# A change to a kernel

A Trainium2 kernel in raw Bass. Each change is traced through the code before it is run; then its result is given, and at the end why.

## The inputs

The reference program's inputs, by name, type and shape:

~~~text
x: float32 [8, 56, 128]
ctx_1024: float32 [8, 1500, 128]
L0_xattn_sa_ln_g: float32 [128]
L0_xattn_sa_ln_b: float32 [128]
L0_xattn_sa_in_w: float32 [384, 128]
L0_xattn_sa_in_b: float32 [384]
L0_xattn_sa_out_w: float32 [128, 128]
L0_xattn_sa_out_b: float32 [128]
L0_xattn_ca_q_ln_g: float32 [128]
L0_xattn_ca_q_ln_b: float32 [128]
L0_xattn_ca_kv_ln_g: float32 [128]
L0_xattn_ca_kv_ln_b: float32 [128]
L0_xattn_ca_in_w: float32 [384, 128]
L0_xattn_ca_in_b: float32 [384]
L0_xattn_ca_out_w: float32 [128, 128]
L0_xattn_ca_out_b: float32 [128]
L0_xattn_moe_ln_g: float32 [128]
L0_xattn_moe_ln_b: float32 [128]
L0_xattn_router_w: float32 [8, 128]
L0_xattn_router_b: float32 [8]
L0_xattn_e_fc1_w: float32 [8, 512, 128]
L0_xattn_e_fc1_b: float32 [8, 512]
L0_xattn_e_fc2_w: float32 [8, 128, 512]
L0_xattn_e_fc2_b: float32 [8, 128]
L1_xattn_Wq: float32 [128, 128]
L1_xattn_bq: float32 [128]
L1_xattn_Wk: float32 [128, 128]
L1_xattn_bk: float32 [128]
L1_xattn_Wv: float32 [128, 128]
L1_xattn_bv: float32 [128]
L1_xattn_Wo: float32 [128, 128]
L1_xattn_bo: float32 [128]
L1_xattn_ln_gamma: float32 [128]
L1_xattn_ln_beta: float32 [128]
~~~

## The kernel

This version passes the check below. Parts that the changes do not touch are left out, as marked.

~~~python
from contextlib import ExitStack
import numpy as np
import concourse.bass as bass
from concourse import mybir
ALU = mybir.AluOpType
ACT = mybir.ActivationFunctionType
AX = mybir.AxisListType
F32 = mybir.dt.float32
BF16 = mybir.dt.bfloat16
B, L, D, T = 8, 56, 128, 1500
H, DH = 16, 8
E, DFF = 8, 512
EPS = 1e-5
N = B * L
TT, TP = 4, 112
PAIRS = H // 2
PR = 2 * DH
K_PART = (0, 0, 0, 1, 1, 2)
Q_PART = (0, 1, 2, 0, 1, 0)
TERMS = len(K_PART)
SROWS = TERMS * PR
MROWS = 2
KROWS = SROWS + MROWS
PC = 2 * L
KC = 125
NCH = T // KC
STEPS = NCH
HSTEP = STEPS // 2
TPAD = KC * (NCH - 1) + 128
THIRD = T // 3
CPT = NCH // 3
VW = 9
VCOLS = 160
SCALE = float(DH) ** -0.5
TILES = PAIRS * 3
CPE = DFF // D
WB = 3
N_LN = 5
RB0, TRI0 = 3 * D, 3 * D + E
K_STEP, BACK_STEP, V_STEP, FORTH_STEP, CTX_STEP = 0, 3, 4, 7, STEPS - 3
Q2_STEP, Q1_STEP = 1, 10
START_TILES = 18
def spread_tiles(own, per):
    tiles = [(0, j) for j in range(TILES - own, TILES)] + [(1, j) for j in range(TILES)]
    assert sum(per) == len(tiles)
    return [tiles[sum(per[:k]):sum(per[:k + 1])] for k in range(STEPS)]
STEP_TILES = spread_tiles(0, (3, 3, 3, 2, 2, 2, 2, 2, 1, 1, 2, 1))
OWN_MX_STEP, NEXT_MX_STEP = 1, 6
FIRST_TILES = spread_tiles(TILES - START_TILES, (3, 3, 3, 3, 2, 2, 2, 3, 2, 2, 2, 3))
FIRST_OWN_MX_STEP, FIRST_NEXT_MX_STEP = 3, 8
SA_STEPS = B + 4
SA_PIECES = {1: (("t", 0, 0), ("t", 0, 1)), 2: (("t", 0, 2), ("k", 0, 0)), 3: (("k", 0, 1), ("k", 0, 2)),
             5: (("t", 1, 0),), 6: (("t", 1, 1),), 7: (("t", 1, 2),)}
class Unit:
    def __init__(self, s, it, c):
        self.s, self.it, self.c = s, it, c
        self.par = c % 2
        self.u = c if it is None else it * 2 + c
    def __add__(self, d):
        return Unit(self.s, self.it, self.c + d)
    def exists(self):
        return self.it is not None or 0 <= self.c < B
    def first(self):
        return self.it is None and self.c == 0
    def tiles(self, k):
        if not (self + 1).exists():
            return []
        return FIRST_TILES[k] if self.first() else STEP_TILES[k]
    def mx_steps(self):
        return (FIRST_OWN_MX_STEP, FIRST_NEXT_MX_STEP) if self.first() else (OWN_MX_STEP, NEXT_MX_STEP)
    def count(self, per, off):
        base = (B * self.s + self.c) * per + off
        return base if self.it is None else self.it * (2 * per) + base
    def pass_par_count(self, per, off):
        base = self.c // 2 * per + off
        return base if self.it is None else self.it * per + base
    def par_count(self, per, off):
        base = (B // 2 * self.s + self.c // 2) * per + off
        return base if self.it is None else self.it * per + base
def wait(eng, sem, value):
    if not isinstance(value, int) or value > 0:
        eng.wait_ge(sem, value)
def run_windows(eng, s, window):
    window(Unit(s, None, 0))
    with eng.Fori(0, 2) as it:
        window(Unit(s, it, 1))
        window(Unit(s, it, 2))
    for u in range(5, B):
        window(Unit(s, None, u))
def build_kernel(nc, x_in, ctx_in, ctxT_in, watt_in, vec_in, rows_in, rwT_in, w1T_in, w2T_in, b2_in,
                 ident_in, mask_in, out):
    with ExitStack() as ctx:
        def sb(name, shape, dt=F32):
            return ctx.enter_context(nc.sbuf_tensor(name, shape, dt))
        def sem(name):
            return ctx.enter_context(nc.semaphore(name))
        ST = ctx.enter_context(nc.psum_tensor("ST", [128, 2, 2, 512], F32))
        SM = ctx.enter_context(nc.psum_tensor("SM", [128, 2, 512], F32))
        PO = ctx.enter_context(nc.psum_tensor("PO", [128, 512], F32))
        MI = ctx.enter_context(nc.psum_tensor("MI", [128, 512], F32))
        MX = [ST[0:MROWS * 4, k % 2, 0, 4 * PC:4 * PC + L].bitcast(BF16) for k in (NEXT_MX_STEP, OWN_MX_STEP)]
        OT = ST[:, FORTH_STEP % 2, 1, 4 * PC:4 * PC + L]
# ... lines 103 to 108 left out
        b2 = sb("b2", [E, 128])
        xt = sb("xt", [TP, TT, D])
        xn = sb("xn", [TP, TT, D])
        hT = sb("hT", [128, N])
        xstat = sb("xstat", [TP, TT, 6])
        xmv = sb("xmv", [TP, TT, 2])
        xvar = sb("xvar", [TP, TT])
        xrstd = sb("xrstd", [TP, TT])
        half_neg = sb("half_neg", [128, 16])
        ones_rows = sb("ones_rows", [MROWS, TPAD], BF16)
        ones_row = sb("ones_row", [1, TP])
        qf = sb("qf", [128, N])
        qr = sb("qr", [128, N])
        qsplit = sb("qsplit", [128, 3, N], BF16)
        qall = sb("qall", [SROWS, PAIRS, N], BF16)
        qst = [sb(f"qst{i}", [KROWS, PAIRS, PC], BF16) for i in range(2)]
        kf = sb("kf", [128, T])
        kr = sb("kr", [128, T])
        ksplit = [sb(f"ksplit{i}", [128, 3, T], BF16) for i in range(2)]
# ... lines 128 to 135 left out
        PT = sb("PT", [128, 2, 2, 4 * PC])
# ... lines 137 to 154 left out
        thr = sb("thr", [128, 2, 4])
        lg = sb("lg", [TP, TT, E])
        cmp = qbd[0:TP].rearrange("p s h q -> p (s h q)")[:, 0:2 * TT * E * E].rearrange(
            "p (s t e f) -> p s t e f", s=2, t=TT, e=E)
        rank = sb("rank", [TP, TT, E])
        top = sb("top", [TP, 3, TT])
        gates = sb("gates", [TP, TT, E])
        gT = sb("gT", [E, N])
        moe = sb("moe", [128, 4 * DFF + CPE * N])
        w1s = [moe[:, DFF * i:DFF * (i + 1)] for i in range(2)]
        w2s = [moe[:, DFF * (2 + i):DFF * (3 + i)].rearrange("f (c d) -> f c d", d=D) for i in range(2)]
        h1 = moe[:, 4 * DFF:].rearrange("f (c n) -> f c n", c=CPE)
        K_BANKS = (MI, ST[:, 0, 0], ST[:, 0, 1])
        def tile_bank(j, banks):
            if j % banks < banks - 2:
                return ST[0:PC, 1, j % banks, 0:THIRD]
            return SM[0:PC, j % 2, 0:THIRD]
        def bias_q(layer):
            return vec[:, WB * layer:WB * layer + 1]
        def bias_k(layer):
            return vec[:, WB * layer + 1:WB * layer + 2]
        def bias_v(layer):
            return vec[:, WB * layer + 2:WB * layer + 3]
        def ln_vec(n, which):
            at = 3 * WB + 2 * n + which
            return vec[:, at:at + 1]
        LN_SA, LN_CAQ, LN_CAKV, LN_MOE, LN_L1 = range(N_LN)
        X_LN = (LN_SA, LN_CAQ, LN_MOE, LN_L1)
# ... lines 183 to 203 left out
        wabs_ready, gam_full, gam_ready, thr_ready, tern1, tern2, tern3, wq_ready = (
            sem("wabs_ready"), sem("gam_full"), sem("gam_ready"), sem("thr_ready"), sem("tern1"), sem("tern2"),
            sem("tern3"), sem("wq_ready"))
# ... lines 207 to 219 left out
        rt_full, lg_ready, cmp_ready, rank_ready, top_ready, gexp_in, gexp_done, gate_step, gates_ready = (
            sem("rt_full"), sem("lg_ready"), sem("cmp_ready"), sem("rank_ready"), sem("top_ready"),
            sem("gexp_in"), sem("gexp_done"), sem("gate_step"), sem("gates_ready"))
        gt_full, gT_ready, b2_full, b2_added = sem("gt_full"), sem("gT_ready"), sem("b2_full"), sem("b2_added")
        fc1_full, gelu_done, fc2_step, expert_added = (
            sem("fc1_full"), sem("gelu_done"), sem("fc2_step"), sem("expert_added"))
# ... lines 226 to 228 left out
        def _(sp):
# ... lines 230 to 233 left out
            def load_ctx(n):
                if n.it is not None or n.c >= 2:
                    sp.wait_ge(xt_full, (n + -2).count(3, 3))
                src = ctx_in[bass.ds(n.u, 1)].rearrange("a (p c) d -> (a p) c d", c=NCH)
                sp.dma_start(cx[n.par][:], src).then_inc(ld_ctx[n.par], 16)
            def load_xT(n):
                sp.wait_ge(vp_full, (n + -2).count(3, 3))
                src = ctxT_in[bass.ds(n.u, 1)].rearrange("a d t -> (a d) t")
                sp.dma_start(xT[n.par][:], src).then_inc(ld_xT[n.par], 16)
# ... lines 243 to 248 left out
            def load_expert(e, j):
                sp.dma_start(w1s[j], w1T_in[bass.ds(e, 1)].rearrange("a i f -> (a i) f")).then_inc(ld_exp[j], 16)
                sp.dma_start(w2s[j], w2T_in[bass.ds(e, 1)].rearrange("a f c d -> (a f) c d")).then_inc(ld_exp[j], 16)
            def load_qall(n):
                sp.wait_ge(qsplit_ready, n + 1)
                for t in range(TERMS):
                    sp.dma_start(qall[t * PR:(t + 1) * PR], qsplit[:, Q_PART[t], :]).then_inc(qall_loaded, 16)
            sp.wait_ge(padded, 1)
            for stack in kst:
                width = stack.shape[2]
                sp.dma_start(stack[SROWS:KROWS], ones_rows[:, 0:width].unsqueeze(1).broadcast_to(
                    [MROWS, PAIRS, width])).then_inc(ld_ones, 16)
            def restack(n, half):
                split = n.count(3, 3) if n.it is None else sp.to_reg(n.count(3, 3))
                if n.s or n.it is not None or n.c >= 2:
                    sp.wait_ge(st_full, (n + -2).count(STEPS, HSTEP * (half + 1)))
                sp.wait_ge(k3_done, split)
                for t in range(TERMS):
                    sp.dma_start(kst[n.par][t * PR:(t + 1) * PR, 4 * half:4 * half + 4, 0:T],
                                 ksplit[n.par][64 * half:64 * half + 64, K_PART[t], :]
                                 ).then_inc(kst_loaded[half][n.par], 16)
            def shift(n, half):
                sp.wait_ge(mx_evac, n.count(2, half + 1))
                sp.dma_start(qst[n.par][SROWS:KROWS, 4 * half:4 * half + 4, :], mrow[:, half, :]
                             ).then_inc(shift_loaded[half][n.par], 16)
            def window(n):
                if n.s == 0 and (n + 3).exists():
                    load_ctx(n + 3)
                if (n + 1).exists():
                    restack(n + 1, 1)
                shift(n, 1)
                if (n + 2).exists():
                    restack(n + 2, 0)
                if (n + 1).exists():
                    shift(n + 1, 0)
                if n.s == 1 and (n + 3).exists():
                    load_xT(n + 3)
            u0, u1 = Unit(0, None, 0), Unit(0, None, 1)
            load_ctx(Unit(0, None, 2))
            restack(u0, 0)
            restack(u0, 1)
            load_expert(0, 0)
            load_expert(1, 1)
            load_qall(0)
            restack(u1, 0)
            shift(u0, 0)
            run_windows(sp, 0, window)
            v0 = Unit(1, None, 0)
            load_xT(v0)
            load_xT(v0 + 1)
            restack(v0, 0)
            restack(v0, 1)
            sp.wait_ge(fc2_step, CPE)
            load_expert(2, 0)
            sp.wait_ge(fc2_step, 2 * CPE)
            load_expert(3, 1)
            with sp.Fori(1, 3) as it:
                for j in range(2):
                    sp.wait_ge(fc2_step, it * (2 * CPE) + (j + 1) * CPE)
                    load_expert(it * 2 + (j + 2), j)
            load_qall(1)
            load_xT(v0 + 2)
            restack(v0 + 1, 0)
            shift(v0, 0)
            run_windows(sp, 1, window)
            sp.wait_ge(x_added, 3)
            sp.dma_start(out.rearrange("(t p) d -> p t d", p=TP), xt[:]).then_inc(stored, 16)
            sp.wait_ge(stored, 16)
        @block.gpsimd
        def _(pool):
            nc.gpsimd.memset(half_neg[:], -0.5)
            nc.gpsimd.memset(mean_w[:], 1.0 / (D * D))
            nc.gpsimd.memset(ones_rows[:], 1.0)
            nc.gpsimd.memset(ones_row[:], 1.0)
            for s in range(2):
                last = nc.gpsimd.memset(kst[s][0:SROWS, :, T:TPAD], 0.0)
            last.then_inc(padded, 1)
            def spread_q(b):
                pool.wait_ge(sa_q, 1)
                wait(pool, sa_sm_full, b - 1)
                nc.gpsimd.tensor_tensor(
                    qbd[:, b % 2], q_sa[:, L * b:L * (b + 1)].unsqueeze(1).broadcast_to([128, H, L]),
                    mask[:, 0:H].unsqueeze(2).broadcast_to([128, H, L]), ALU.mult).then_inc(sa_qbd, 1)
            def token_rstd(n):
                pool.wait_ge(xvar_ready, n + 1)
                nc.gpsimd.tensor_tensor(xrstd[:], xvar[:], half_neg[0:TP, 0:TT], ALU.pow).then_inc(xrstd_ready, 1)
            def ctx_rstd(n):
                pool.wait_ge(cvar_ready, n.count(1, 1))
                nc.gpsimd.tensor_tensor(crstd[:], cvar[:], half_neg[0:KC, 0:NCH], ALU.pow).then_inc(crstd_ready, 1)
            def k_rest(n, i):
                wait(pool, k3_done, n.count(3, i - 2))
                pool.wait_ge(k_evac, n.count(6, 2 * i + 2))
                c = slice(THIRD * i, THIRD * (i + 1))
                nc.gpsimd.tensor_tensor(kr[:, c], kf[:, c], ksplit[n.par][:, 0, c], ALU.subtract).then_inc(kr_done, 1)
            def k_third_part(n, i):
                pool.wait_ge(k2_done, n.count(3, i + 1))
                c = slice(THIRD * i, THIRD * (i + 1))
                nc.gpsimd.tensor_tensor(ksplit[n.par][:, 2, c], kr[:, c], ksplit[n.par][:, 1, c],
                                        ALU.subtract).then_inc(k3_done, 1)
            def k_parts(n, ln_unit):
                k_rest(n, 0)
                k_rest(n, 1)
                k_third_part(n, 0)
                k_rest(n, 2)
                k_third_part(n, 1)
                k_third_part(n, 2)
                if ln_unit is not None:
                    ctx_rstd(ln_unit)
            def window(n):
                ln_unit = n + 3 if n.s == 0 and (n + 3).exists() else None
                if (n + 2).exists():
                    k_parts(n + 2, ln_unit)
            pool.wait_ge(padded, 1)
            token_rstd(0)
            u0, u1 = Unit(0, None, 0), Unit(0, None, 1)
            pool.wait_ge(ld_mask, 16)
            spread_q(0)
            spread_q(1)
            for i in range(SA_STEPS):
# ... lines 368 to 375 left out
                for kind, unit, third in SA_PIECES.get(i - 1, ()):
                    if kind == "k":
                        k_rest(u0, third)
                for kind, unit, third in SA_PIECES.get(i - 3, ()):
                    if kind == "k":
                        k_third_part(u0, third)
            token_rstd(1)
            k_parts(u1, None)
            run_windows(pool, 0, window)
            token_rstd(2)
            v0 = Unit(1, None, 0)
            k_parts(v0, None)
            token_rstd(3)
            k_parts(v0 + 1, None)
            run_windows(pool, 1, window)
        @block.scalar
        def _(act):
            def evac_sa_v():
                for i in range(2):
                    act.wait_ge(sa_vp_full, i + 1)
                    if i == 0:
                        act.wait_ge(v_ones, 1)
                    dst = vaug_sa[:, 4 * i:4 * i + 4, 0:H * VW].rearrange("k b (h c) -> k b h c", c=VW)[:, :, :, 0:DH]
                    nc.scalar.activation(dst, ST[0:L, 0, i].rearrange("k (b h c) -> k b h c", b=4, c=DH),
                                         ACT.Copy).then_inc(sa_v_evac, 1)
            def evac_xT(n, thirds=range(3)):
                for i in thirds:
                    act.wait_ge(xt_full, n.count(3, i + 1))
                    if i == 0 and (n.it is not None or n.c >= 2):
                        act.wait_ge(vp_full, (n + -2).count(3, 3))
                    nc.scalar.activation(xT[n.par][:, THIRD * i:THIRD * (i + 1)], MI[:, 0:THIRD], ACT.Identity,
                                         bias=ln_vec(LN_CAKV, 1), scale=ln_vec(LN_CAKV, 0)).then_inc(xt_evac, 1)
            def evac_k(n, i, bank=MI):
                act.wait_ge(kp_full, n.count(3, i + 1))
                if i == 0:
                    for half in range(2):
                        wait(act, kst_loaded[half][n.par], n.par_count(16 * TERMS, 0))
                wait(act, kr_done, n.count(3, i - 2))
                c = slice(THIRD * i, THIRD * (i + 1))
                nc.scalar.activation(kf[:, c], bank[:, 0:THIRD], ACT.Identity, bias=bias_k(n.s + 1)).then_inc(k_evac, 1)
                nc.scalar.activation(ksplit[n.par][:, 0, c], bank[:, 0:THIRD], ACT.Identity,
                                     bias=bias_k(n.s + 1)).then_inc(k_evac, 1)
            def evac_v(n, i):
                act.wait_ge(vp_full, n.count(3, i + 1))
                if i == 0:
                    if n.s == 0 and n.it is None and n.c < 2:
                        act.wait_ge(v_ones, 1)
                    else:
                        act.wait_ge(pv_done, (n + -2).count(STEPS, STEPS))
                dst = vaug[n.par][:, CPT * i:CPT * (i + 1), 0:H * VW].rearrange(
                    "k b (h c) -> k b h c", c=VW)[:, :, :, 0:DH]
                nc.scalar.activation(dst, MI[0:KC, :].rearrange("k (b h c) -> k b h c", b=CPT, c=DH),
                                     ACT.Copy).then_inc(v_evac, 1)
            def evac_mx(n, half):
                act.wait_ge(mx_full, n.count(2, half + 1))
                prev = n + -1
                if n.s or n.it is not None or n.c >= 1:
                    act.wait_ge(shift_loaded[half][prev.par], prev.par_count(16, 16))
                nc.scalar.activation(mrow[:, half, :], MX[half], ACT.Copy
                                     ).then_inc(mx_evac, 1)
            def exp_step(n, k):
                act.wait_ge(st_full, n.count(STEPS, k + 1))
                wait(act, pv_done, n.count(STEPS, k - 1))
                nc.scalar.activation(PT[:, k % 2], ST[:, k % 2, :, 0:4 * PC], ACT.Exp, scale=SCALE
                                     ).then_inc(exp_done, 1)
            def evac_po(n):
                act.wait_ge(pv_done, n.count(STEPS, STEPS))
                nc.scalar.activation(po[:], PO[:, 0:2 * PC], ACT.Copy).then_inc(po_evac, 1)
            def evac_on(n):
                act.wait_ge(ld_vec, 16)
                act.wait_ge(ont_full, n.count(1, 1))
                nc.scalar.activation(attnT[:, bass.ds(n.u * L, L)], OT, ACT.Identity,
                                     bias=bias_v(n.s + 1)).then_inc(ont_evac, 1)
# ... lines 449 to 466 left out
            def start_pass(s):
                first = Unit(s, None, 0)
                for i in range(3):
                    evac_v(first, i)
                if s == 0:
                    evac_xT(first + 2, (0, 1))
                evac_mx(first, 0)
                if s == 0:
                    evac_xT(first + 2, (2,))
            def finish_pass(s):
                last = Unit(s, None, B - 1)
                evac_po(last)
                evac_on(last)
# ... lines 480 to 486 left out
            def evac_piece(kind, unit, third):
                n = Unit(0, None, unit)
                if kind == "t":
                    evac_xT(n, (third,))
                else:
                    evac_k(n, third)
            for i in range(SA_STEPS):
# ... lines 494 to 501 left out
                if 0 <= i - 1 < B:
                    b = i - 1
                    act.wait_ge(sa_tp_full, b + 1)
                    wait(act, sa_pv, b - 1)
                    nc.scalar.activation(PT[0:L, b % 2], ST[0:L, b % 2, :, 0:4 * PC], ACT.Copy).then_inc(sa_pt, 1)
                if i < B:
                    act.wait_ge(sa_sub, i + 1)
                    nc.scalar.activation(p_sa[:, i % 2], p_sa[:, i % 2], ACT.Exp, scale=SCALE).then_inc(sa_exp, 1)
                if 0 <= i - 2 < B:
                    b = i - 2
# ... lines 512 to 515 left out
                    evac_piece(*pieces[1])
            for i in range(3):
                evac_k(u1, i, K_BANKS[i])
            start_pass(0)
            run_windows(act, 0, window)
            finish_pass(0)
            v0 = Unit(1, None, 0)
            for i in range(3):
                evac_k(v0, i, K_BANKS[i])
            act.wait_ge(gexp_in, 1)
            nc.scalar.activation(gates[:], lg[:], ACT.Exp).then_inc(gexp_done, 1)
            def gelus(it):
                for i in range(2 * CPE):
                    act.wait_ge(ld_vec, 16)
                    act.wait_ge(fc1_full, it * (2 * CPE) + (i + 1))
                    if not isinstance(it, int) or i >= CPE:
                        act.wait_ge(fc2_step, it * (2 * CPE) + (i + 1 - CPE))
                    c = i % CPE
                    nc.scalar.activation(h1[:, c], ST[:, c // 2, c % 2, 0:N], ACT.Gelu,
                                         bias=vec[:, bass.ds(it * (2 * CPE) + (B1_AT + i), 1)]).then_inc(gelu_done, 1)
            gelus(0)
            with act.Fori(1, E // 2) as it:
# ... lines 538 to 544 left out
        def _(dve):
            def token_ln(n):
                if n == 0:
                    dve.wait_ge(ld_x, 32)
                elif n == 3:
                    dve.wait_ge(expert_added, E)
                else:
                    dve.wait_ge(x_added, n)
                for t in range(TT):
                    last = nc.vector.bn_stats(xstat[:, t], xt[:, t])
                last.then_inc(xstat_ready, 1)
                dve.wait_ge(xstat_ready, n + 1)
                for t in range(TT):
                    last = nc.vector.bn_aggr(xmv[:, t], xstat[:, t])
                last.then_inc(xmv_ready, 1)
                dve.wait_ge(xmv_ready, n + 1)
                nc.vector.tensor_scalar(xvar[:], xmv[:, :, 1], EPS, None, ALU.add).then_inc(xvar_ready, 1)
                dve.wait_ge(xrstd_ready, n + 1)
                for t in range(TT):
                    last = nc.vector.tensor_scalar(xn[:, t], xt[:, t], xmv[:, t, 0:1], xrstd[:, t:t + 1],
                                                   ALU.subtract, ALU.mult)
                last.then_inc(xn_ready, 1)
            def token_gain(n):
                dve.wait_ge(lnt_full, n + 1)
                if n == 0:
                    dve.wait_ge(ld_vec, 16)
                nc.vector.tensor_scalar(hT[:], SM[:, 0, 0:N], ln_vec(X_LN[n], 0), ln_vec(X_LN[n], 1),
                                        ALU.mult, ALU.add).then_inc(hT_ready, 1)
# ... lines 573 to 585 left out
            def ctx_stats(n, chunks):
                if chunks[0] == 0:
                    dve.wait_ge(ld_ctx[n.par], n.par_count(16, 16))
                for c in chunks:
                    last = nc.vector.bn_stats(cstat[:, c], cx[n.par][:, c])
                if chunks[-1] == NCH - 1:
                    last.then_inc(cstat_ready, 1)
            def ctx_aggregate(n):
                for c in range(NCH):
                    last = nc.vector.bn_aggr(cmv[:, c], cstat[:, c])
                last.then_inc(cmv_ready, 1)
                dve.wait_ge(cmv_ready, n.count(1, 1))
                nc.vector.tensor_scalar(cvar[:], cmv[:, :, 1], EPS, None, ALU.add).then_inc(cvar_ready, 1)
            def ctx_normalise(n, thirds=range(3)):
                dve.wait_ge(crstd_ready, n.count(1, 1))
                for i in thirds:
                    for c in range(CPT * i, CPT * (i + 1)):
                        last = nc.vector.tensor_scalar(cx[n.par][:, c], cx[n.par][:, c], cmv[:, c, 0:1],
                                                       crstd[:, c:c + 1], ALU.subtract, ALU.mult)
                    last.then_inc(cn_ready, 1)
            def k_second_part(n, i):
                dve.wait_ge(kr_done, n.count(3, i + 1))
                c = slice(THIRD * i, THIRD * (i + 1))
                nc.vector.tensor_copy(ksplit[n.par][:, 1, c], kr[:, c]).then_inc(k2_done, 1)
            def reduce_tile(n, j, banks=2):
                dve.wait_ge(sm_full, n.count(TILES, j + 1))
                nc.vector.tensor_reduce(mxp[:, j // 3, j % 3:j % 3 + 1], tile_bank(j, banks), AX.X,
                                        ALU.max).then_inc(sm_red, 1)
            def max_parts(n, half):
                dve.wait_ge(sm_red, n.count(TILES, TILES // 2 * (half + 1)))
                nc.vector.tensor_reduce(nmx[:], mxp[:, 4 * half:4 * half + 4], AX.X, ALU.max, negate=True
                                        ).then_inc(nmx_ready, 1)
                wait(dve, mx_full, n.count(2, half))
                dve.wait_ge(nmx_ready, n.count(2, half + 1))
                nc.vector.tensor_copy(mparts[:, 0], nmx[:]).then_inc(m1_ready, 1)
                dve.wait_ge(m1_ready, n.count(2, half + 1))
                nc.vector.tensor_tensor(mparts[:, 1], nmx[:], mparts[:, 0], ALU.subtract).then_inc(mparts_ready, 1)
            def place_q(n, half):
                if n.it is None and n.c == 0 and half == 0:
                    dve.wait_ge(qall_loaded, 16 * TERMS * (n.s + 1))
                if n.s or n.it is not None or n.c >= 2:
                    dve.wait_ge(st_full, (n + -2).count(STEPS, HSTEP * (half + 1)))
                pairs = slice(4 * half, 4 * half + 4)
                for hh in range(2):
                    last = nc.vector.tensor_scalar(
                        qst[n.par][0:SROWS, pairs, L * hh:L * (hh + 1)], qall[:, pairs, bass.ds(n.u * L, L)],
                        mask[0:SROWS, H + hh:H + hh + 1], None, ALU.mult)
                last.then_inc(qst_ready, 1)
            def normalise(bank, full, rden_sem, done, full_at, rden_at, par):
                dve.wait_ge(full, full_at)
                heads = bank[0:L].rearrange("q (h x) -> q h x", x=32)
                nc.vector.reciprocal(rden[:], heads[:, :, DH]).then_inc(rden_sem, 1)
                dve.wait_ge(rden_sem, rden_at)
                nc.vector.tensor_tensor(on[:, par], heads[:, :, 0:DH],
                                        rden[:].unsqueeze(2).broadcast_to([L, H, DH]), ALU.mult).then_inc(done, 1)
            def normalise_unit(n):
                normalise(MI, pot_full, rden_ready, norm_done, n.count(1, 1), n.count(1, 1), n.par)
            def add_projection(n):
                dve.wait_ge(op_full, n + 1)
                nc.vector.tensor_tensor(xt[:], xt[:], PO[0:TP, :].rearrange("p (t d) -> p t d", t=TT), ALU.add
                                        ).then_inc(x_added, 1)
            def window(n):
# ... lines 648 to 651 left out
                for k in range(STEPS):
                    tiles = n.tiles(k)
                    if tiles:
                        if k == 5 and ln_unit is not None:
                            dve.wait_ge(cstat_ready, ln_unit.count(1, 1))
                        reduce_tile(n + tiles[0][0], tiles[0][1])
                        if k == 0 and not n.first():
# ... lines 659 to 691 left out
            dve.wait_ge(sa_qp_full, 1)
            nc.vector.tensor_scalar(q_sa[:], MI[:, 0:N], bias_q(0), None, ALU.add).then_inc(sa_q, 1)
            dve.wait_ge(cstat_ready, u0.count(1, 1))
            ctx_aggregate(u0)
            nc.vector.tensor_reduce(wabs[:], watt[:, 2], AX.X, ALU.add, apply_absolute_value=True
                                    ).then_inc(wabs_ready, 1)
            for i in range(SA_STEPS):
# ... lines 699 to 713 left out
                if i == 0:
                    dve.wait_ge(gam_full, 1)
                    nc.vector.tensor_copy(gam[:], MI[:, 0:4]).then_inc(gam_ready, 1)
                    ctx_normalise(u0, (0, 1))
                if i == 1:
                    ctx_normalise(u0, (2,))
                    ctx_stats(u1, every)
                if i == 2:
                    dve.wait_ge(cstat_ready, u1.count(1, 1))
                    ctx_aggregate(u1)
                if i == 4:
# ... lines 725 to 729 left out
                if i == 7:
                    dve.wait_ge(cstat_ready, (u0 + 2).count(1, 1))
                    ctx_aggregate(u0 + 2)
                if i in (9, 10, 11):
# ... lines 734 to 753 left out
            dve.wait_ge(tern3, 1)
            nc.vector.tensor_tensor(watt[:, 2], watt[:, 2], wt[:, 1], ALU.add).then_inc(wq_ready, 1)
            def start_pass(s):
                first = Unit(s, None, 0)
                place_q(first, 0)
                place_q(first, 1)
                for j in range(START_TILES):
                    reduce_tile(first, j, banks=4)
                    if j == START_TILES - 2:
                        place_q(first + 1, 0)
                    if j in (1, 4, 7):
                        k_second_part(first + 1, j // 3)
                    if j == TILES // 2 - 1:
                        max_parts(first, 0)
            def finish_pass(s):
                normalise_unit(Unit(s, None, B - 1))
                add_projection(s + 1)
            start_pass(0)
            run_windows(dve, 0, window)
            finish_pass(0)
            v0 = Unit(1, None, 0)
            token_ln(2)
            token_gain(2)
            dve.wait_ge(ld_rows, 48)
            dve.wait_ge(rt_full, 1)
            rb = rows[:, RB0:RB0 + E].unsqueeze(1).broadcast_to([TP, TT, E])
            nc.vector.tensor_tensor(lg[:], SM[0:TP, 1, 0:TT * E].rearrange("p (t e) -> p t e", t=TT), rb, ALU.add
                                    ).then_inc(lg_ready, 1)
            dve.wait_ge(lg_ready, 1)
            mine = lg[:].unsqueeze(3).broadcast_to([TP, TT, E, E])
            other = lg[:].unsqueeze(2).broadcast_to([TP, TT, E, E])
            tri = rows[:, TRI0:TRI0 + E * E].unsqueeze(1).broadcast_to([TP, TT, E * E])
            nc.vector.tensor_tensor(cmp[:, 0], other, mine, ALU.is_gt)
            nc.vector.tensor_tensor(cmp[:, 1], other, mine, ALU.is_equal)
            nc.vector.tensor_reduce(top[:, 0], lg[:], AX.X, ALU.max).then_inc(cmp_ready, 1)
            dve.wait_ge(cmp_ready, 1)
            eq = cmp[:, 1].rearrange("p t e f -> p t (e f)")
# ... lines 791 to 796 left out
            nc.vector.tensor_tensor(lg[:], lg[:], top[:, 0].unsqueeze(2).broadcast_to([TP, TT, E]), ALU.subtract
                                    ).then_inc(gexp_in, 1)
            dve.wait_ge(gexp_in, 1)
            nc.vector.tensor_scalar(rank[:], rank[:], 1.5, None, ALU.is_lt).then_inc(rank_ready, 1)
            dve.wait_ge(gexp_done, 1)
            dve.wait_ge(rank_ready, 1)
            nc.vector.tensor_tensor(gates[:], gates[:], rank[:], ALU.mult).then_inc(gate_step, 1)
            dve.wait_ge(gate_step, 1)
            nc.vector.tensor_reduce(top[:, 1], gates[:], AX.X, ALU.add).then_inc(gate_step, 1)
            dve.wait_ge(gate_step, 2)
            nc.vector.reciprocal(top[:, 2], top[:, 1]).then_inc(gate_step, 1)
            dve.wait_ge(gate_step, 3)
            nc.vector.tensor_tensor(gates[:], gates[:], top[:, 2].unsqueeze(2).broadcast_to([TP, TT, E]), ALU.mult
                                    ).then_inc(gates_ready, 1)
            for i in range(3):
                k_second_part(v0, i)
            def add_experts(it):
                for j in range(2):
                    dve.wait_ge(fc2_step, it * (2 * CPE) + (j + 1) * CPE)
                    wait(dve, expert_added, it * 2 + j)
                    for t in range(TT):
                        last = nc.vector.scalar_tensor_tensor(
                            out=xt[:, t], in0=SM[0:TP, j, D * t:D * (t + 1)], scalar=gates[:, t, bass.ds(it * 2 + j, 1)],
                            in1=xt[:, t], op0=ALU.mult, op1=ALU.add)
                    last.then_inc(expert_added, 1)
            add_experts(0)
            dve.wait_ge(gt_full, 1)
            nc.vector.tensor_copy(gT[:], MI[0:E, 0:N]).then_inc(gT_ready, 1)
            dve.wait_ge(b2_full, 1)
            dve.wait_ge(expert_added, 2)
            nc.vector.tensor_tensor(xt[:], xt[:], MI[0:TP, :].rearrange("p (t d) -> p t d", t=TT), ALU.add
                                    ).then_inc(b2_added, 1)
            dve.wait_ge(b2_added, 1)
            with dve.Fori(1, E // 2) as it:
                add_experts(it)
# ... lines 832 to 838 left out
        def _(pe):
            mm = nc.tensor.matmul
            def misc_free(prev):
                if prev is not None:
                    pe.wait_ge(*prev)
            def transpose_tokens(n):
                pe.wait_ge(xn_ready, n + 1)
                for t in range(TT):
                    last = nc.tensor.transpose(SM[:, 0, TP * t:TP * (t + 1)], xn[:, t], ident[0:TP, 0:TP])
                last.then_inc(lnt_full, 1)
            def project_q(n, ln):
                pe.wait_ge(hT_ready, ln + 1)
                mm(SM[:, 0, 0:N], watt[:, n + 1, 0], hT[:], start=True, stop=True).then_inc(qp_full, 1)
            def project_out(n, done):
                pe.wait_ge(*done)
                for t in range(TT):
                    tile = PO[0:TP, D * t:D * (t + 1)]
                    mm(tile, attnT[:, TP * t:TP * (t + 1)], watt[:, n, 3], start=True, stop=False)
                    last = mm(tile, ones_row[:], rows[0:1, D * n:D * (n + 1)], start=False, stop=True)
                last.then_inc(op_full, 1)
            def transpose_ctx(n, i, prev):
                misc_free(prev)
                pe.wait_ge(cn_ready, n.count(3, i + 1))
                for c in range(CPT):
                    last = nc.tensor.transpose(MI[:, KC * c:KC * (c + 1)], cx[n.par][:, CPT * i + c],
                                               ident[0:KC, 0:KC])
                last.then_inc(xt_full, 1)
                return xt_evac, n.count(3, i + 1)
            def project_k(n, i, prev, bank=MI):
                misc_free(prev)
                if n.s == 0:
                    pe.wait_ge(xt_evac, n.count(3, i + 1))
                else:
                    pe.wait_ge(ld_xT[n.par], n.pass_par_count(16, 16))
                mm(bank[:, 0:THIRD], watt[:, n.s + 1, 1], xT[n.par][:, THIRD * i:THIRD * (i + 1)],
                   start=True, stop=True).then_inc(kp_full, 1)
                return k_evac, n.count(6, 2 * i + 2)
            def project_v(n, i, prev):
                misc_free(prev)
                if i == 0 and n.s == 0:
                    pe.wait_ge(xt_evac, n.count(3, 3))
                for c in range(CPT):
                    at = KC * (CPT * i + c)
                    last = mm(MI[0:KC, D * c:D * (c + 1)], xT[n.par][:, at:at + KC], watt[:, n.s + 1, 2],
                              start=True, stop=True)
                last.then_inc(vp_full, 1)
                return v_evac, n.count(3, i + 1)
            def project_k_apart(n, prev):
                for i in range(3):
                    last = project_k(n, i, prev, K_BANKS[i])
                return last
            def transpose_max(n, half):
                pe.wait_ge(mparts_ready, n.count(2, half + 1))
                nc.tensor.transpose(MX[half], mparts[:].rearrange("q m p -> q (m p)"),
                                    identb[0:PC, 0:PC]).then_inc(mx_full, 1)
            def transpose_po(bank):
                for half in range(2):
                    for hh in range(2):
                        at = 256 * half + (128 - VW) * hh
                        last = mm(bank[0:L, at:at + 128], po[:, PC * half + L * hh:PC * half + L * (hh + 1)],
                                  ident[:], start=True, stop=True, skip_group_check=True)
                return last
            def output_back(n, prev):
                misc_free(prev)
                pe.wait_ge(po_evac, n.count(1, 1))
                transpose_po(MI).then_inc(pot_full, 1)
                return norm_done, n.count(1, 1)
            def output_forth(n):
                pe.wait_ge(norm_done, n.count(1, 1))
                mm(OT, on[:, n.par].rearrange("q h d -> q (h d)"), ident[0:L, 0:L], start=True, stop=True
                   ).then_inc(ont_full, 1)
# ... lines 910 to 927 left out
            def max_tile(n, j, banks=2):
                if j == 0:
                    pe.wait_ge(qst_ready, n.count(2, 1))
                    pe.wait_ge(kst_loaded[0][n.par], n.par_count(16 * TERMS, 16 * TERMS))
                if j == TILES // 2:
                    pe.wait_ge(qst_ready, n.count(2, 2))
                    pe.wait_ge(kst_loaded[1][n.par], n.par_count(16 * TERMS, 16 * TERMS))
                wait(pe, sm_red, n.count(TILES, j + 1 - banks))
                at = THIRD * (j % 3)
                mm(tile_bank(j, banks), qst[n.par][0:SROWS, j // 3], kst[n.par][0:SROWS, j // 3, at:at + THIRD],
                   start=True, stop=True).then_inc(sm_full, 1)
            def values(n, k):
                half = k // HSTEP
                pe.wait_ge(exp_done, n.count(STEPS, k + 1))
                if k == 0:
                    wait(pe, po_evac, n.count(1, 0))
                if k < HSTEP:
                    pe.wait_ge(v_evac, n.count(3, (2 * k + 1) // CPT + 1))
                for cc in range(2):
                    c = 2 * (k % HSTEP) + cc
                    for p in range(4):
                        at = 2 * VW * (4 * half + p)
                        last = mm(PO[32 * p:32 * p + 32, PC * half:PC * (half + 1)], vaug[n.par][:, c, at:at + 32],
                                  PT[0:KC, k % 2, cc, PC * p:PC * (p + 1)], start=(k == 0 and cc == 0),
                                  stop=(k % HSTEP == HSTEP - 1 and cc == 1), skip_group_check=True)
                last.then_inc(pv_done, 1)
# ... lines 954 to 986 left out
            pe.wait_ge(hT_ready, 1)
            mm(MI[:, 0:N], watt[:, 0, 0], hT[:], start=True, stop=True).then_inc(sa_qp_full, 1)
            mm(PO[:, 0:N], watt[:, 0, 1], hT[:], start=True, stop=True).then_inc(sa_kp_full, 1)
            for i in range(2):
# ... lines 991 to 997 left out
            pe.wait_ge(padded, 1)
            mm(MI[:, 0:4], mean_w[:], wabs[:], start=True, stop=True).then_inc(gam_full, 1)
            prev = (gam_ready, 1)
            def piece(kind, unit, third, prev):
                n = Unit(0, None, unit)
                if kind == "t":
                    return transpose_ctx(n, third, prev)
                return project_k(n, third, prev)
# ... lines 1006 to 1051 left out
                if len(pieces) > 1:
                    prev = piece(*pieces[1], prev)
                if 0 <= i - 3 < B:
                    b = i - 3
                    pe.wait_ge(sa_po, b + 1)
                    wait(pe, sa_norm, b)
                    transpose_po(SM[:, 1]).then_inc(sa_pot, 1)
            pe.wait_ge(ld_rows, 48)
            project_out(0, (sa_att, B))
            transpose_tokens(1)
            pe.wait_ge(padded, 1)
            pe.wait_ge(ld_ones, 32)
            project_q(0, 1)
            prev = project_k_apart(u1, prev)
            def start_pass(s, prev):
                first = Unit(s, None, 0)
                for j in range(START_TILES):
                    max_tile(first, j, banks=4)
                    if j in (1, 4, 7):
                        prev = project_v(first, j // 3, prev)
                    if s == 0 and j in (10, 13, 16):
                        prev = transpose_ctx(first + 2, (10, 13, 16).index(j), prev)
                    if j == TILES // 2 + 3:
                        transpose_max(first, 0)
            def finish_pass(s):
                last = Unit(s, None, B - 1)
                values(last, STEPS - 1)
                prev = output_back(last, (v_evac, last.count(3, 3)))
                output_forth(last)
                return prev
            start_pass(0, prev)
            run_windows(pe, 0, window)
            prev = finish_pass(0)
            project_out(1, (ont_evac, B))
            v0 = Unit(1, None, 0)
            pe.wait_ge(wq_ready, 1)
            prev = project_k_apart(v0, prev)
            transpose_tokens(2)
            pe.wait_ge(hT_ready, 3)
            for t in range(TT):
                last = mm(SM[0:TP, 1, E * t:E * (t + 1)], hT[:, TP * t:TP * (t + 1)], rwT[:], start=True, stop=True)
            last.then_inc(rt_full, 1)
            def experts(it):
                def fc1(i):
                    j, c = i // CPE, i % CPE
                    if c == 0:
                        pe.wait_ge(ld_exp[j], it * 32 + 32)
                    if not isinstance(it, int) or i >= CPE:
                        pe.wait_ge(gelu_done, it * (2 * CPE) + (i + 1 - CPE))
                    mm(ST[:, c // 2, c % 2, 0:N], w1s[j][:, D * c:D * (c + 1)], hT[:], start=True, stop=True
                       ).then_inc(fc1_full, 1)
                def fc2(i):
                    j, c = i // CPE, i % CPE
                    pe.wait_ge(gelu_done, it * (2 * CPE) + (i + 1))
                    if i == 0 and isinstance(it, int):
                        pe.wait_ge(lg_ready, 1)
                    if c == 0 and not isinstance(it, int):
                        pe.wait_ge(expert_added, it * 2 + (j - 1))
                    for t in range(TT):
                        last = mm(SM[0:TP, j, D * t:D * (t + 1)], h1[:, c, TP * t:TP * (t + 1)], w2s[j][:, c],
                                  start=(c == 0 and t == 0), stop=(c == CPE - 1), skip_group_check=True)
                    last.then_inc(fc2_step, 1)
                fc1(0)
                for i in range(2 * CPE):
                    if i + 1 < 2 * CPE:
                        fc1(i + 1)
                    fc2(i)
            misc_free(prev)
            experts(0)
            pe.wait_ge(gates_ready, 1)
            for t in range(TT):
                last = nc.tensor.transpose(MI[0:E, TP * t:TP * (t + 1)], gates[:, t], ident[0:TP, 0:TP])
            last.then_inc(gt_full, 1)
            pe.wait_ge(gT_ready, 1)
            for t in range(TT):
                last = mm(MI[0:TP, D * t:D * (t + 1)], gT[:, TP * t:TP * (t + 1)], b2[:], start=True, stop=True)
            last.then_inc(b2_full, 1)
            with pe.Fori(1, E // 2) as it:
                experts(it)
            prev = (b2_added, 1)
            transpose_tokens(3)
            project_q(1, 3)
            prev = project_k_apart(v0 + 1, prev)
            start_pass(1, prev)
            run_windows(pe, 1, window)
            prev = finish_pass(1)
            project_out(2, (ont_evac, 2 * B))
def _orders():
    n = np.arange(D)
    q_order = (n % PAIRS) * PR + n // PAIRS
    k_order = ((n // 64) * 4 + n % 4) * PR + n % 64 // 4
    half, member, pair, dim = n // 64, n // 32 % 2, n // 8 % 4, n % 8
    o_order = (8 * half + 2 * pair + member) * DH + dim
    return q_order, k_order, o_order
def kernel(**inputs):
# ... lines 1147 to 1151 left out
    def attention(wq, wk, wv, wo, k_order):
        return np.stack([wq.T[:, q_order], wk.T[:, k_order], wv.T, wo.T[o_order]])
# ... lines 1154 to 1165 left out
    before = np.tril(np.ones((E, E), np.float32), -1)
# ... lines 1167 to 1184 left out
    for name, array in arrays.items():
        feeds[f"in_{name}"] = np.ascontiguousarray(array)
        args.append(nc.dram_tensor(f"in_{name}", array.shape, F32, kind="ExternalInput").ap())
    args.append(nc.dram_tensor("out_x", (N, D), F32, kind="ExternalOutput").ap())
# ... lines 1189 to 1192 left out
~~~

## The check

Each version is built for the chip and then run in the instruction-level simulator with its race detector on. The run must end, and the outputs must be finite and agree with the reference within bounds. A version can fail by a data race, a semaphore race, a deadlock, NaN or inf, wrong values, a read of memory that it has not written, or a refusal by the build. The simulator fills memory that was never written with NaN and refuses most reads of bytes that still belong to an earlier tile.

## Change 1, to the kernel above

~~~diff
--- before.py
+++ after.py
@@ -46,7 +46,7 @@
     return [tiles[sum(per[:k]):sum(per[:k + 1])] for k in range(STEPS)]
 STEP_TILES = spread_tiles(0, (3, 3, 3, 2, 2, 2, 2, 2, 1, 1, 2, 1))
 OWN_MX_STEP, NEXT_MX_STEP = 1, 6
-FIRST_TILES = spread_tiles(TILES - START_TILES, (3, 3, 3, 3, 2, 2, 2, 3, 2, 2, 2, 3))
+FIRST_TILES = spread_tiles(TILES - START_TILES, (3, 3, 3, 3, 2, 2, 3, 3, 2, 2, 2, 2))
 FIRST_OWN_MX_STEP, FIRST_NEXT_MX_STEP = 3, 8
 SA_STEPS = B + 4
 SA_PIECES = {1: (("t", 0, 0), ("t", 0, 1)), 2: (("t", 0, 2), ("k", 0, 0)), 3: (("k", 0, 1), ("k", 0, 2)),
@@ -115,6 +115,7 @@
         xvar = sb("xvar", [TP, TT])
         xrstd = sb("xrstd", [TP, TT])
         half_neg = sb("half_neg", [128, 16])
+        euler = sb("euler", [TP, TT, E])
         ones_rows = sb("ones_rows", [MROWS, TPAD], BF16)
         ones_row = sb("ones_row", [1, TP])
         qf = sb("qf", [128, N])
@@ -164,7 +165,7 @@
         w1s = [moe[:, DFF * i:DFF * (i + 1)] for i in range(2)]
         w2s = [moe[:, DFF * (2 + i):DFF * (3 + i)].rearrange("f (c d) -> f c d", d=D) for i in range(2)]
         h1 = moe[:, 4 * DFF:].rearrange("f (c n) -> f c n", c=CPE)
-        K_BANKS = (MI, ST[:, 0, 0], ST[:, 0, 1])
+        K_BANKS = (ST[:, 0, 0], ST[:, 0, 1], MI)
         def tile_bank(j, banks):
             if j % banks < banks - 2:
                 return ST[0:PC, 1, j % banks, 0:THIRD]
@@ -290,26 +291,26 @@
             load_expert(0, 0)
             load_expert(1, 1)
             load_qall(0)
+            shift(u0, 0)
             restack(u1, 0)
-            shift(u0, 0)
             run_windows(sp, 0, window)
             v0 = Unit(1, None, 0)
             load_xT(v0)
             load_xT(v0 + 1)
-            restack(v0, 0)
-            restack(v0, 1)
             sp.wait_ge(fc2_step, CPE)
             load_expert(2, 0)
             sp.wait_ge(fc2_step, 2 * CPE)
             load_expert(3, 1)
+            restack(v0, 0)
+            restack(v0, 1)
             with sp.Fori(1, 3) as it:
                 for j in range(2):
                     sp.wait_ge(fc2_step, it * (2 * CPE) + (j + 1) * CPE)
                     load_expert(it * 2 + (j + 2), j)
             load_qall(1)
             load_xT(v0 + 2)
+            shift(v0, 0)
             restack(v0 + 1, 0)
-            shift(v0, 0)
             run_windows(sp, 1, window)
             sp.wait_ge(x_added, 3)
             sp.dma_start(out.rearrange("(t p) d -> p t d", p=TP), xt[:]).then_inc(stored, 16)
@@ -317,6 +318,7 @@
         @block.gpsimd
         def _(pool):
             nc.gpsimd.memset(half_neg[:], -0.5)
+            nc.gpsimd.memset(euler[:], float(np.e))
             nc.gpsimd.memset(mean_w[:], 1.0 / (D * D))
             nc.gpsimd.memset(ones_rows[:], 1.0)
             nc.gpsimd.memset(ones_row[:], 1.0)
@@ -345,9 +347,14 @@
                 c = slice(THIRD * i, THIRD * (i + 1))
                 nc.gpsimd.tensor_tensor(ksplit[n.par][:, 2, c], kr[:, c], ksplit[n.par][:, 1, c],
                                         ALU.subtract).then_inc(k3_done, 1)
-            def k_parts(n, ln_unit):
+            def gates_exp():
+                pool.wait_ge(gexp_in, 1)
+                nc.gpsimd.tensor_tensor(gates[:], euler[:], lg[:], ALU.pow).then_inc(gexp_done, 1)
+            def k_parts(n, ln_unit, between=None):
                 k_rest(n, 0)
                 k_rest(n, 1)
+                if between is not None:
+                    between()
                 k_third_part(n, 0)
                 k_rest(n, 2)
                 k_third_part(n, 1)
@@ -384,7 +391,7 @@
             run_windows(pool, 0, window)
             token_rstd(2)
             v0 = Unit(1, None, 0)
-            k_parts(v0, None)
+            k_parts(v0, None, gates_exp)
             token_rstd(3)
             k_parts(v0 + 1, None)
             run_windows(pool, 1, window)
@@ -522,8 +529,6 @@
             v0 = Unit(1, None, 0)
             for i in range(3):
                 evac_k(v0, i, K_BANKS[i])
-            act.wait_ge(gexp_in, 1)
-            nc.scalar.activation(gates[:], lg[:], ACT.Exp).then_inc(gexp_done, 1)
             def gelus(it):
                 for i in range(2 * CPE):
                     act.wait_ge(ld_vec, 16)
@@ -774,6 +779,7 @@
             v0 = Unit(1, None, 0)
             token_ln(2)
             token_gain(2)
+            k_second_part(v0, 0)
             dve.wait_ge(ld_rows, 48)
             dve.wait_ge(rt_full, 1)
             rb = rows[:, RB0:RB0 + E].unsqueeze(1).broadcast_to([TP, TT, E])
@@ -808,8 +814,8 @@
             dve.wait_ge(gate_step, 3)
             nc.vector.tensor_tensor(gates[:], gates[:], top[:, 2].unsqueeze(2).broadcast_to([TP, TT, E]), ALU.mult
                                     ).then_inc(gates_ready, 1)
-            for i in range(3):
-                k_second_part(v0, i)
+            k_second_part(v0, 1)
+            k_second_part(v0, 2)
             def add_experts(it):
                 for j in range(2):
                     dve.wait_ge(fc2_step, it * (2 * CPE) + (j + 1) * CPE)
@@ -1058,11 +1064,11 @@
                     transpose_po(SM[:, 1]).then_inc(sa_pot, 1)
             pe.wait_ge(ld_rows, 48)
             project_out(0, (sa_att, B))
+            prev = project_k_apart(u1, prev)
             transpose_tokens(1)
             pe.wait_ge(padded, 1)
             pe.wait_ge(ld_ones, 32)
             project_q(0, 1)
-            prev = project_k_apart(u1, prev)
             def start_pass(s, prev):
                 first = Unit(s, None, 0)
                 for j in range(START_TILES):
@@ -1075,23 +1081,30 @@
                         transpose_max(first, 0)
             def finish_pass(s):
                 last = Unit(s, None, B - 1)
+                k_unit = Unit(1, None, 0) if s == 0 else None
                 values(last, STEPS - 1)
+                if k_unit:
+                    pe.wait_ge(wq_ready, 1)
+                    project_k(k_unit, 0, None, K_BANKS[0])
                 prev = output_back(last, (v_evac, last.count(3, 3)))
+                if k_unit:
+                    project_k(k_unit, 1, None, K_BANKS[1])
                 output_forth(last)
+                if k_unit:
+                    prev = project_k(k_unit, 2, prev, K_BANKS[2])
                 return prev
             start_pass(0, prev)
             run_windows(pe, 0, window)
             prev = finish_pass(0)
             project_out(1, (ont_evac, B))
             v0 = Unit(1, None, 0)
-            pe.wait_ge(wq_ready, 1)
-            prev = project_k_apart(v0, prev)
             transpose_tokens(2)
             pe.wait_ge(hT_ready, 3)
             for t in range(TT):
                 last = mm(SM[0:TP, 1, E * t:E * (t + 1)], hT[:, TP * t:TP * (t + 1)], rwT[:], start=True, stop=True)
             last.then_inc(rt_full, 1)
             def experts(it):
+                ahead = CPE - 1 if isinstance(it, int) else 1
                 def fc1(i):
                     j, c = i // CPE, i % CPE
                     if c == 0:
@@ -1111,10 +1124,11 @@
                         last = mm(SM[0:TP, j, D * t:D * (t + 1)], h1[:, c, TP * t:TP * (t + 1)], w2s[j][:, c],
                                   start=(c == 0 and t == 0), stop=(c == CPE - 1), skip_group_check=True)
                     last.then_inc(fc2_step, 1)
-                fc1(0)
+                for i in range(ahead):
+                    fc1(i)
                 for i in range(2 * CPE):
-                    if i + 1 < 2 * CPE:
-                        fc1(i + 1)
+                    if i + ahead < 2 * CPE:
+                        fc1(i + ahead)
                     fc2(i)
             misc_free(prev)
             experts(0)
@@ -1129,9 +1143,9 @@
             with pe.Fori(1, E // 2) as it:
                 experts(it)
             prev = (b2_added, 1)
+            prev = project_k_apart(v0 + 1, prev)
             transpose_tokens(3)
             project_q(1, 3)
-            prev = project_k_apart(v0 + 1, prev)
             start_pass(1, prev)
             run_windows(pe, 1, window)
             prev = finish_pass(1)
~~~

### Trace

1. The hunks in order.
- `FIRST_TILES`: one tile moves from step 11 to step 6.
- `euler`, `[TP, TT, E]` F32: 4·8·4 = 128 bytes per partition, a small growth.
- `K_BANKS`: from (MI, ST00, ST01) to (ST00, ST01, MI).
- SP: both `shift(first, 0)` calls move ahead of `restack(first+1, 0)`, and `restack(v0, 0/1)` moves behind `load_expert(2, 0)` and `load_expert(3, 1)`.
- Pool: memset of `euler`, and `gates_exp` inside `k_parts(v0)`.
- ACT: the `gexp_in` wait and the Exp go.
- DVE: `k_second_part(v0, 0)` moves ahead of the router.
- PE: `project_k_apart(u1)` and `project_k_apart(v0+1)` move ahead of the token transposes, v0's K projections move into `finish_pass(0)`, and `fc1` runs 3 ahead in `experts(0)`.

2. `FIRST_TILES`. Sum: 3+3+3+3+2+2+3+3+2+2+2+2 = 30. The list holds 6 own tiles (18..23) plus 24, so the assert holds. Own tiles fill steps 0 and 1. Next-unit totals are 3, 6, 8, 10, 13, 16, 18, 20, 22, 24 for steps 2 to 11. Tile 11 was last in step 6 and is now its middle tile; tile 12 moves from step 7 to step 6.

3. Does a mid-step tile 11, or an earlier tile 12, break `max_parts` or block? `STEP_TILES` totals are 3, 6, 9, 11, 13, so tile 11 already starts step 4 there, with tile 12 behind it. `max_parts(n, 0)` waits for `sm_red` at 12, which DVE itself has already produced. The transpose comes at step 8, when 16 tiles are reduced. Tile 12 needs `qst_ready` 4 and `kst_loaded[1][1]` 96. `restack(u1, 1)` has no `st_full` wait for c = 1 and stands ahead of `shift(u0, 1)`. DVE's call of `place_q(n+1, 1)` is in left-out window lines; the ordinary window needs it before step 4, though a special case for the first window cannot be excluded. No printed line shows a fault.

4. PE in `finish_pass(0)`. `values(last, 11)` waits for `exp_done` of step 11; ACT is FIFO, so step 10's read of ST[:, 0] has ended. Then `wq_ready`, and `project_k(v0, 0, None, ST00)` waits for `ld_xT[0]` at `pass_par_count(16, 16)` = 16. SP's `load_xT(v0)` waits for `vp_full` (8−2)·3+3 = 21, unit 6's V. SP's last window holds only `shift(7, 1)`, which needs nothing PE issues later. The load therefore arrives. `if k_unit` is true for an object without `__bool__` or `__len__`.

5. Are the other banks free there? `project_k(1)` writes ST01, also read only by even exp steps. OT is `ST[:, 1, 1]`, a different bank. `project_k(2)` writes MI with prev = `norm_done` 8, after DVE's last read of MI. ACT does `evac_po`, `evac_on`, then `evac_k(v0, i, K_BANKS[i])`. Its waits need `po_evac`→`pot_full`→`norm_done`→`ont_full`, and PE issues `output_forth` before the MI projection. Neither side holds the other. The returned prev is `k_evac` 8·6+6 = 54, waited before `experts(0)`; `project_out` has waited for `ont_evac` 8, so OT is read before fc1 writes ST11.

6. `experts(0)`, `ahead` = 3. `fc1(0..2)` run first, then trip 0 gives `fc1(3)`, `fc2(0)`; four distinct ST banks. Trip 1: `fc1(4)` waits `ld_exp[1]` 32 and `gelu_done` 1, so ST00 is read. Trip 4: `fc1(7)` waits `gelu_done` 4. Trips 5 to 7 add no fc1. Gelu 4 waits `fc1_full` 5 and `fc2_step` 1, and `fc2(0)` precedes `fc1(4)`. Total fc1 is 8. In the loop `ahead` = 1: it = 1, `fc1(0)` waits `gelu_done` 5 and `ld_exp[0]` 64, as before. The h1 slots are held by gelu's `fc2_step` wait.

7. SP: can `restack(v0)` behind `fc2_step` 8 form a cycle? `experts(0)` needs experts 0 and 1, lg and gelus, none of them `kst`. Experts 2 and 3 are queued before the restack. The restack waits for `k3_done` 27, then the SP loop loads expert 4 once `fc2_step` is 12. `k3_done` 27 rests on Pool and DVE, traced next.

8. Pool: `k_rest(v0, 0)`, `k_rest(v0, 1)`, `gates_exp`, third part 0, rest 2, third parts 1 and 2. DVE: `token_gain(2)`, `k_second_part(v0, 0)` with `kr_done` 25, router, `gexp_in`, `gexp_done`, gates, second parts 1 and 2.
- `token_rstd(2)` precedes `k_parts`, so token_ln(2) finishes.
- `kr_done` 25 needs `k_evac` 50, which ACT supplies.
- `rt_full` comes from PE without Pool's later work.
- After `gexp_done`, DVE reaches second part 1 (`kr_done` 26). Pool's third part 0 has `k2_done` 25 already; rest 2 waits `k3_done` 24 and `k_evac` 54; DVE's second part 2 gets 27.
This chain ends with `k3_done` 27, and step 7 closes with it.

9. `gates_exp`: `euler[:] pow lg[:]` has the operand order of `xvar pow half_neg`, so it computes e^lg. All operands are SBUF F32 of `[112, 4, 8]`, legal for GpSimd. `euler` is written before the `padded` increment, and `pool.wait_ge(padded, 1)` stands before any use; the Trainium skill's GPSIMD warning about consecutive Pool instructions concerns partitions another core wrote, and here each core reads its own. `lg` is ordered by the increment on the subtraction, and its exponents are at most 0: finite, near Exp. DVE waits `gexp_done` before multiplying. `gexp_done` still has one incrementer.

10. ACT without its wait: do gelus lose an order? They write h1, a region of `moe` of its own, and read ST after `fc1_full`. `gates` and `lg` are no longer touched there.

11. `project_k_apart(u1)` earlier. It follows `project_out(0, (sa_att, B))`; the last attention result implies ST reads through `sa_pt` are done. Every bank also waits the old prev, and MI has the same prev as before. K reads `xT` and `watt`, neither of which needs `padded` or `ld_ones`. Some self-attention lines are left out and decide nothing printed against this. MX[0] in ST00 is written at j = 15, after `project_v` at j = 1 waited for all `k_evac`.

12. `project_k_apart(v0+1)` earlier: the last `fc2(7)` waited for the final gelu, so ST00 and ST01 are free; MI has `b2_added`. ACT's matching evacuation is partly left out; its printed pattern uses `K_BANKS[i]`. The projection does not write SM[:, 0], whose transpose still waits `xn_ready` 4.

13. SP's early shifts: `shift(u0, 0)` needs `mx_evac` 1. Before it ACT needs V evacuations and `evac_xT(u2, (0, 1))`, supplied at j = 10 and 13, ahead of the transpose at j = 15. None needs `kst_loaded[0][1]`; `max_tile(u1, 0)` first comes in the window. For v0 the value is 17 and the same argument applies; `load_xT(v0+2)` needs `vp_full` 27 from j = 7.

14. Weighing: no cycle and no uncovered bank was found. The riskiest new access is v0's K projection into ST00 in `finish_pass`, closed by the `exp_done` wait in `values(last, STEPS - 1)`. Residual risk lies in the unprinted window and self-attention lines. The forecast is a pass.

Verdict before the run: it passes the check (chance of passing: 88 in 100).

### Result

The version failed with a data race.

~~~text
RaceCondition: Single-core race (core 0)
READ(gates) without proper synchronization with prior op WRITE(gates) which is DVE instruction #725, but this READ is only synchronized with DVE instructions through #724.
Prior Instruction I-3236 : DVE TensorTensor wait:S[gate_step]>=3 out=[dt.float32@gates_set:[[32, 112], [1, 32]]] in=[dt.float32@gates_set:[[32, 112], [1, 32]], dt.float32@top_set+8:[[12, 112], [1, 4], [0, 8]]] op=AluOpType.mult  update:S[gates_ready]++1
Current Instruction I-3242 : DVE TensorScalarPtr wait:S[fc2_step]>=4 out=[dt.float32@xt_set:[[512, 112], [1, 128]]] in=[dt.float32@SM_set:[[1024, 112], [1, 128]], dt.float32@gates_set:[[32, 112], [1, 1]], dt.float32@xt_set:[[512, 112], [1, 128]]] op0=AluOpType.mult reverse0=False op1=AluOpType.add reverse1=False apply_transpose=False is_tensor_scalar_addr=False is_scalar_tensor_tensor=True is_tensor_tensor_scan=False negate_second_output=False 
~~~

## Trying a fix

The prior write is the final gates multiply, DVE #725, behind `gate_step` 3. The current read is the first `scalar_tensor_tensor` of `add_experts(0)`, behind `fc2_step` 4, and it knows DVE only through #724, the reciprocal. PE reaches fc2(3) without waiting for `gates_ready`. Before the change, `k_second_part(v0, 0)` followed the multiply: its `k2_done` 25 released Pool's third part 0, then rest 2 raised `kr_done` 27, for which DVE's second part 2 waited. That chain closed the multiply. Moving second part 0 ahead of the router breaks it: `kr_done` 27 now rests on nothing after #725. DVE has to wait for its own `gates_ready` before reading. Placing that wait just before `add_experts(0)` keeps the early second part, and the ordering carries into the later loop too.

~~~diff
--- before.py
+++ after.py
@@ -826,4 +826,5 @@
                             in1=xt[:, t], op0=ALU.mult, op1=ALU.add)
                     last.then_inc(expert_added, 1)
+            dve.wait_ge(gates_ready, 1)
             add_experts(0)
             dve.wait_ge(gt_full, 1)
~~~

The multiply itself raises `gates_ready` to 1, so the wait orders every later gates read after #725. It stands behind its producer in DVE's queue, which needs only `gate_step` 3, so it adds no cycle; PE's wait for the same count is unaffected. The remaining risk is a second lost ordering hidden by this stop, in the later expert loop or the start of the second pass, where projections and shifts moved. The printed waits there appear to hold, so a pass is likely. Chance of passing: 87 in 100.

The patched version passed the check.

The run confirms that the wait on `gates_ready` closes the race and the check found no second fault behind it; the patched version was not run on a chip. It is a cure: the wait names the write's own increment and stands behind it in DVE's queue. It takes back no part of the change, the early `k_second_part(v0, 0)` included. The moved hunks were run only together, so none is proven alone.

## Why change 1 failed

The rule comes from the message: DVE program order alone does not order a read after a write.

On a chip (not run), the Trainium skill's VectorE page measured a stale scalar operand with consecutive ops and says one intervening DVE op removes it. Two copies stand between here, so harm is unlikely on that measurement, which is no guarantee.

The trace in hindsight. Step 8 went wrong. It listed "gates, second parts 1 and 2" and tested the reordering only for deadlock, closing on "`k3_done` 27". It never asked what the old position of `k_second_part(v0, 0)` had ordered, and no step visited `scalar=gates[:, t, bass.ds(it * 2 + j, 1)]` in `add_experts`. The assumption was that a moved DVE block carries away no order if its own waits are still met.

The printed code shows otherwise. In the version that failed, DVE had no wait for `gates_ready`, and its waits between the write and the read were `kr_done` 26 and 27, then `fc2_step` 4. `k2_done` 26 does follow the write, but Pool awaits it only after `k_rest(v0, 2)`, too late for `kr_done` 27 to carry it. Step 9 checked how DVE's multiply waits for `gexp_done`, and stopped before the reader of `gates`. Step 14 was wrong to place the residual risk in the unprinted lines and to forecast a pass: the write, the read and every wait between them are printed. The counts recomputed in steps 2, 6 and 8 hold.

To carry over. When a DVE block with a cross-engine handshake moves ahead of a write on DVE, take each later DVE read of that result and trace its waits back to an increment on that write or on a later DVE compute instruction, or find an explicit drain between the two. Checking the moved block for cycles is not enough.
